# Semaphore ordering in a DLRM tower kernel: Vector-engine table preparation and the reuse of one-hot slots by the look-up matmuls

A Trainium2 kernel in raw Bass, reviewed for correctness before it was run.

## The reference

~~~python
import numpy as np
import jax
import jax.numpy as jnp
def _softmax(x, axis=-1):
    return jax.nn.softmax(x, axis=axis)
def _gelu(x):
    return jax.nn.gelu(x, approximate=True)
def _silu(x):
    return jax.nn.silu(x)
def _sigmoid(x):
    return jax.nn.sigmoid(x)
def _layernorm(x, axis=-1, eps=1e-05):
    m = jnp.mean(x, axis=axis, keepdims=True)
    v = jnp.var(x, axis=axis, keepdims=True)
    return (x - m) / jnp.sqrt(v + eps)
def _scatter_add(tgt, idx, src, axis=0):
    return tgt.at[idx].add(src)
def _segment_sum(src, seg, n):
    return jax.ops.segment_sum(src, seg, n)
kernel_name = 'mk_dlrm_tower_d1_rec_r8_61b547'
def setup_inputs(seed: int=0):
    np.random.seed(seed)
    _w = jnp.asarray
    def _rec_inputs():
        import jax
        import jax.numpy as jnp
        _tk = jax.random.key(seed)
        dense_ctx = jax.random.normal(jax.random.fold_in(_tk, 190), (2048, 16), jnp.float32)
        ids = jnp.stack([jax.random.randint(jax.random.fold_in(_tk, 200 + f), (2048,), 0, v, jnp.int32) for f, v in enumerate([12500, 1000, 12500, 12500, 12500, 1000, 1000, 1250, 12500, 12500, 125000, 12500, 125000, 12500, 12500, 1250, 125000, 12500, 1250, 12500, 12500, 125000, 1250, 1250, 125000, 1250, 1250, 1000, 125000, 12500, 1000, 1250, 1000, 12500, 1250, 1250, 12500, 1250, 1000, 12500])], axis=1)
        tbl_0 = 0.05 * jax.random.normal(jax.random.fold_in(_tk, 500 + 0), (12500, 32), jnp.float32)
        tbl_1 = 0.05 * jax.random.normal(jax.random.fold_in(_tk, 500 + 1), (1000, 32), jnp.float32)
        tbl_2 = 0.05 * jax.random.normal(jax.random.fold_in(_tk, 500 + 2), (12500, 32), jnp.float32)
        tbl_3 = 0.05 * jax.random.normal(jax.random.fold_in(_tk, 500 + 3), (12500, 32), jnp.float32)
        tbl_4 = 0.05 * jax.random.normal(jax.random.fold_in(_tk, 500 + 4), (12500, 32), jnp.float32)
        tbl_5 = 0.05 * jax.random.normal(jax.random.fold_in(_tk, 500 + 5), (1000, 32), jnp.float32)
        tbl_6 = 0.05 * jax.random.normal(jax.random.fold_in(_tk, 500 + 6), (1000, 32), jnp.float32)
        tbl_7 = 0.05 * jax.random.normal(jax.random.fold_in(_tk, 500 + 7), (1250, 32), jnp.float32)
        tbl_8 = 0.05 * jax.random.normal(jax.random.fold_in(_tk, 500 + 8), (12500, 32), jnp.float32)
        tbl_9 = 0.05 * jax.random.normal(jax.random.fold_in(_tk, 500 + 9), (12500, 32), jnp.float32)
        tbl_10 = 0.05 * jax.random.normal(jax.random.fold_in(_tk, 500 + 10), (125000, 32), jnp.float32)
        tbl_11 = 0.05 * jax.random.normal(jax.random.fold_in(_tk, 500 + 11), (12500, 32), jnp.float32)
        tbl_12 = 0.05 * jax.random.normal(jax.random.fold_in(_tk, 500 + 12), (125000, 32), jnp.float32)
        tbl_13 = 0.05 * jax.random.normal(jax.random.fold_in(_tk, 500 + 13), (12500, 32), jnp.float32)
        tbl_14 = 0.05 * jax.random.normal(jax.random.fold_in(_tk, 500 + 14), (12500, 32), jnp.float32)
        tbl_15 = 0.05 * jax.random.normal(jax.random.fold_in(_tk, 500 + 15), (1250, 32), jnp.float32)
        tbl_16 = 0.05 * jax.random.normal(jax.random.fold_in(_tk, 500 + 16), (125000, 32), jnp.float32)
        tbl_17 = 0.05 * jax.random.normal(jax.random.fold_in(_tk, 500 + 17), (12500, 32), jnp.float32)
        tbl_18 = 0.05 * jax.random.normal(jax.random.fold_in(_tk, 500 + 18), (1250, 32), jnp.float32)
        tbl_19 = 0.05 * jax.random.normal(jax.random.fold_in(_tk, 500 + 19), (12500, 32), jnp.float32)
        tbl_20 = 0.05 * jax.random.normal(jax.random.fold_in(_tk, 500 + 20), (12500, 32), jnp.float32)
        tbl_21 = 0.05 * jax.random.normal(jax.random.fold_in(_tk, 500 + 21), (125000, 32), jnp.float32)
        tbl_22 = 0.05 * jax.random.normal(jax.random.fold_in(_tk, 500 + 22), (1250, 32), jnp.float32)
        tbl_23 = 0.05 * jax.random.normal(jax.random.fold_in(_tk, 500 + 23), (1250, 32), jnp.float32)
        tbl_24 = 0.05 * jax.random.normal(jax.random.fold_in(_tk, 500 + 24), (125000, 32), jnp.float32)
        tbl_25 = 0.05 * jax.random.normal(jax.random.fold_in(_tk, 500 + 25), (1250, 32), jnp.float32)
        tbl_26 = 0.05 * jax.random.normal(jax.random.fold_in(_tk, 500 + 26), (1250, 32), jnp.float32)
        tbl_27 = 0.05 * jax.random.normal(jax.random.fold_in(_tk, 500 + 27), (1000, 32), jnp.float32)
        tbl_28 = 0.05 * jax.random.normal(jax.random.fold_in(_tk, 500 + 28), (125000, 32), jnp.float32)
        tbl_29 = 0.05 * jax.random.normal(jax.random.fold_in(_tk, 500 + 29), (12500, 32), jnp.float32)
        tbl_30 = 0.05 * jax.random.normal(jax.random.fold_in(_tk, 500 + 30), (1000, 32), jnp.float32)
        tbl_31 = 0.05 * jax.random.normal(jax.random.fold_in(_tk, 500 + 31), (1250, 32), jnp.float32)
        tbl_32 = 0.05 * jax.random.normal(jax.random.fold_in(_tk, 500 + 32), (1000, 32), jnp.float32)
        tbl_33 = 0.05 * jax.random.normal(jax.random.fold_in(_tk, 500 + 33), (12500, 32), jnp.float32)
        tbl_34 = 0.05 * jax.random.normal(jax.random.fold_in(_tk, 500 + 34), (1250, 32), jnp.float32)
        tbl_35 = 0.05 * jax.random.normal(jax.random.fold_in(_tk, 500 + 35), (1250, 32), jnp.float32)
        tbl_36 = 0.05 * jax.random.normal(jax.random.fold_in(_tk, 500 + 36), (12500, 32), jnp.float32)
        tbl_37 = 0.05 * jax.random.normal(jax.random.fold_in(_tk, 500 + 37), (1250, 32), jnp.float32)
        tbl_38 = 0.05 * jax.random.normal(jax.random.fold_in(_tk, 500 + 38), (1000, 32), jnp.float32)
        tbl_39 = 0.05 * jax.random.normal(jax.random.fold_in(_tk, 500 + 39), (12500, 32), jnp.float32)
        _rk = jax.random.fold_in(_tk, 7)
        W_top1 = 0.0354441 * jax.random.normal(jax.random.fold_in(_tk, 801), (796, 512), jnp.float32)
        W_top2 = 0.0441942 * jax.random.normal(jax.random.fold_in(_tk, 802), (512, 256), jnp.float32)
        W_top3 = 0.0625 * jax.random.normal(jax.random.fold_in(_tk, 803), (256, 1), jnp.float32)
        b_top1 = jnp.zeros((512,), jnp.float32)
        b_top2 = jnp.zeros((256,), jnp.float32)
        return (dense_ctx, ids, tbl_0, tbl_1, tbl_2, tbl_3, tbl_4, tbl_5, tbl_6, tbl_7, tbl_8, tbl_9, tbl_10, tbl_11, tbl_12, tbl_13, tbl_14, tbl_15, tbl_16, tbl_17, tbl_18, tbl_19, tbl_20, tbl_21, tbl_22, tbl_23, tbl_24, tbl_25, tbl_26, tbl_27, tbl_28, tbl_29, tbl_30, tbl_31, tbl_32, tbl_33, tbl_34, tbl_35, tbl_36, tbl_37, tbl_38, tbl_39, W_top1, b_top1, W_top2, b_top2, W_top3)
    dense_ctx, ids, tbl_0, tbl_1, tbl_2, tbl_3, tbl_4, tbl_5, tbl_6, tbl_7, tbl_8, tbl_9, tbl_10, tbl_11, tbl_12, tbl_13, tbl_14, tbl_15, tbl_16, tbl_17, tbl_18, tbl_19, tbl_20, tbl_21, tbl_22, tbl_23, tbl_24, tbl_25, tbl_26, tbl_27, tbl_28, tbl_29, tbl_30, tbl_31, tbl_32, tbl_33, tbl_34, tbl_35, tbl_36, tbl_37, tbl_38, tbl_39, W_top1, b_top1, W_top2, b_top2, W_top3 = _rec_inputs()
    def _L0_rec_setup():
        import jax, jax.numpy as jnp
        import numpy as np
        NUM_FIELDS = 40
        _I_IDX, _J_IDX = np.triu_indices(NUM_FIELDS, k=1)
        key = jax.random.key(seed)
        k1, k2 = jax.random.split(key)
        batch, num_fields, embed_dim = (1024, NUM_FIELDS, 32)
        num_interactions = num_fields * (num_fields - 1) // 2
        embeddings = jax.random.normal(k1, (batch, num_fields, embed_dim), dtype=jnp.float32)
        W = jax.random.normal(k2, (num_interactions, embed_dim, embed_dim), dtype=jnp.float32)
        return {'embeddings': embeddings, 'W': W}
    _L0_rec_all = _L0_rec_setup()
    _L0_rec_in = {k: v for k, v in _L0_rec_all.items() if k in ('W',)}
    del _L0_rec_all
    return {'dense_ctx': dense_ctx, 'ids': ids, 'tbl_0': tbl_0, 'tbl_1': tbl_1, 'tbl_2': tbl_2, 'tbl_3': tbl_3, 'tbl_4': tbl_4, 'tbl_5': tbl_5, 'tbl_6': tbl_6, 'tbl_7': tbl_7, 'tbl_8': tbl_8, 'tbl_9': tbl_9, 'tbl_10': tbl_10, 'tbl_11': tbl_11, 'tbl_12': tbl_12, 'tbl_13': tbl_13, 'tbl_14': tbl_14, 'tbl_15': tbl_15, 'tbl_16': tbl_16, 'tbl_17': tbl_17, 'tbl_18': tbl_18, 'tbl_19': tbl_19, 'tbl_20': tbl_20, 'tbl_21': tbl_21, 'tbl_22': tbl_22, 'tbl_23': tbl_23, 'tbl_24': tbl_24, 'tbl_25': tbl_25, 'tbl_26': tbl_26, 'tbl_27': tbl_27, 'tbl_28': tbl_28, 'tbl_29': tbl_29, 'tbl_30': tbl_30, 'tbl_31': tbl_31, 'tbl_32': tbl_32, 'tbl_33': tbl_33, 'tbl_34': tbl_34, 'tbl_35': tbl_35, 'tbl_36': tbl_36, 'tbl_37': tbl_37, 'tbl_38': tbl_38, 'tbl_39': tbl_39, 'W_top1': W_top1, 'b_top1': b_top1, 'W_top2': W_top2, 'b_top2': b_top2, 'W_top3': W_top3, 'L0_rec_W': _L0_rec_in['W']}
def reference(dense_ctx, ids, tbl_0, tbl_1, tbl_2, tbl_3, tbl_4, tbl_5, tbl_6, tbl_7, tbl_8, tbl_9, tbl_10, tbl_11, tbl_12, tbl_13, tbl_14, tbl_15, tbl_16, tbl_17, tbl_18, tbl_19, tbl_20, tbl_21, tbl_22, tbl_23, tbl_24, tbl_25, tbl_26, tbl_27, tbl_28, tbl_29, tbl_30, tbl_31, tbl_32, tbl_33, tbl_34, tbl_35, tbl_36, tbl_37, tbl_38, tbl_39, W_top1, b_top1, W_top2, b_top2, W_top3, L0_rec_W):
    import jax
    import jax.numpy as jnp
    def _L0_rec_ref(embeddings, W):
        import jax, jax.numpy as jnp
        import numpy as np
        NUM_FIELDS = 40
        _I_IDX, _J_IDX = np.triu_indices(NUM_FIELDS, k=1)
        vi = embeddings[:, _I_IDX, :]
        vj = embeddings[:, _J_IDX, :]
        return jnp.einsum('bke,kef,bkf->bk', vi, W, vj)
    e = jnp.stack([tbl_0[ids[:, 0]], tbl_1[ids[:, 1]], tbl_2[ids[:, 2]], tbl_3[ids[:, 3]], tbl_4[ids[:, 4]], tbl_5[ids[:, 5]], tbl_6[ids[:, 6]], tbl_7[ids[:, 7]], tbl_8[ids[:, 8]], tbl_9[ids[:, 9]], tbl_10[ids[:, 10]], tbl_11[ids[:, 11]], tbl_12[ids[:, 12]], tbl_13[ids[:, 13]], tbl_14[ids[:, 14]], tbl_15[ids[:, 15]], tbl_16[ids[:, 16]], tbl_17[ids[:, 17]], tbl_18[ids[:, 18]], tbl_19[ids[:, 19]], tbl_20[ids[:, 20]], tbl_21[ids[:, 21]], tbl_22[ids[:, 22]], tbl_23[ids[:, 23]], tbl_24[ids[:, 24]], tbl_25[ids[:, 25]], tbl_26[ids[:, 26]], tbl_27[ids[:, 27]], tbl_28[ids[:, 28]], tbl_29[ids[:, 29]], tbl_30[ids[:, 30]], tbl_31[ids[:, 31]], tbl_32[ids[:, 32]], tbl_33[ids[:, 33]], tbl_34[ids[:, 34]], tbl_35[ids[:, 35]], tbl_36[ids[:, 36]], tbl_37[ids[:, 37]], tbl_38[ids[:, 38]], tbl_39[ids[:, 39]]], axis=1)
    z = _L0_rec_ref(e, L0_rec_W)
    z = z.reshape(z.shape[0], -1)
    h = jnp.concatenate([z, dense_ctx], axis=1)
    h = jnp.maximum(h @ W_top1 + b_top1, 0.0)
    h = jnp.maximum(h @ W_top2 + b_top2, 0.0)
    y = h @ W_top3
    return y
_drawn_inputs = setup_inputs
def setup_inputs(seed=0):
    import zlib
    import numpy as np
    out = dict(_drawn_inputs(seed))
    spreads = {'b_top1': (0.0, 0.1), 'b_top2': (0.0, 0.1)}
    factors = {}
    for name, (base, spread) in spreads.items():
        noise = np.random.default_rng([zlib.crc32(name.encode()), seed]).standard_normal(out[name].shape)
        drawn = base * np.exp(spread * noise) if base else spread * noise
        out[name] = jnp.asarray(drawn.astype(out[name].dtype))
    for name, factor in factors.items():
        out[name] = (out[name] * factor).astype(out[name].dtype)
    return out
~~~

## The kernel before

This version failed with a data race:

~~~text
RaceCondition: Single-core race (core 0)
WRITE(z_sb) without proper synchronization with prior op READ(z_sb) which is DVE instruction #2, but this WRITE is only synchronized with DVE instructions through #1.
Prior Instruction I-1721 : DVE TensorTensor wait:S[table_copied]>=2 out=[dt.bfloat16@tables_16_set+256:[[10752, 128], [384, 8], [1, 128]]] in=[dt.float32@z_sb_set+3584:[[6144, 128], [1, 1024]], dt.bfloat16@tables_16_set+128:[[10752, 128], [384, 8], [1, 128]]] op=AluOpType.subtract  update:S[table_split]++1
Current Instruction I-1723 : DVE TensorTensor wait:S[table_copied]>=3 out=[dt.float32@z_sb_set+3584:[[6144, 128], [1, 1280]]] in=[dt.float32@z_sb_set+1024:[[6144, 128], [1, 1280]], dt.bfloat16@tables_16_set+3072:[[10752, 128], [384, 10], [1, 128]]] op=AluOpType.subtract  update:S[table_split]++1
~~~

~~~python
from contextlib import ExitStack
import numpy as np
import concourse.bass as bass
from concourse import mybir
F32 = mybir.dt.float32
I32 = mybir.dt.int32
BF16 = mybir.dt.bfloat16
F16 = mybir.dt.float16
ALU = mybir.AluOpType
ACT = mybir.ActivationFunctionType
P = 128
FIELDS = 40
E = 32
PER = P // E
GROUPS = FIELDS // PER
NB = 512
TILES = NB // P
HOT_GROUPS = 3
GATHERED = list(range(HOT_GROUPS, GROUPS))
TABLE_PARTS = 3
HOT_SLOTS = 3
BURSTS = [(g, c) for c in range(GROUPS) for g in range(c + 1)]
BURST_UNITS = [1 if g == c else 2 for g, c in BURSTS]
BURST_START = [sum(BURST_UNITS[:n]) for n in range(len(BURSTS))]
UNITS = sum(BURST_UNITS)
T_SLOTS = 3
PROD_SLOTS = 6
BATCHES = UNITS // 2
Z_SLOTS = E // PER
Z_BANKS = -(-BATCHES // Z_SLOTS)
Z_RING = 12
E_RING = 14
ROW_SLOTS = 10
H1_TILES = 4
H2_TILES = 2
DENSE_AT = PER * (BATCHES - (Z_BANKS - 1) * Z_SLOTS)
DIAGONAL = [[(0, 1), (1, 2), (0, 3)], [(2, 0), (3, 1), (2, 3)]]
W_PIECES = [(0, 4), (4, 6), (6, 8), (8, 10)]
assert UNITS % 2 == 0
def block_of(g, c):
    return c * (c + 1) // 2 + g
def first_unit(k, b):
    return k * UNITS + BURST_START[b]
def last_unit_with(k, c):
    b = block_of(c, GROUPS - 1)
    return first_unit(k, b) + BURST_UNITS[b] - 1
def item(k, c):
    return k * GROUPS + c
def hot_pieces(k, h, blocks):
    return [("hot", k, h, n) for n in range(blocks[h])]
def layer1_pieces(k, m):
    return [("layer1", k, m, kb) for kb in range(Z_BANKS)]
def layer2_pieces(k, m):
    return [("layer2", k, m, j) for j in range(H1_TILES)]
def layer3_pieces(k):
    return [("layer3", k, j) for j in range(H2_TILES)]
def between(k, chunks, blocks):
    at = {}
    ahead = []
    if k + 1 < chunks:
        for h in range(HOT_GROUPS):
            ahead += hot_pieces(k + 1, h, blocks)
        ahead.append(("turn", k + 1, HOT_GROUPS))
    if k == 0:
        for c in range(HOT_GROUPS + 1, GROUPS):
            at.setdefault(block_of(0, c) - 2, []).append(("turn", 0, c))
        begin = block_of(0, HOT_GROUPS + 1)
        room = len(BURSTS) - begin
        for n, piece in enumerate(ahead):
            at.setdefault(begin + n * room // len(ahead), []).append(piece)
        return settle(at)
    order = layer1_pieces(k - 1, 0) + [("turn", k, 4), ("turn", k, 5)] + layer1_pieces(k - 1, 1)
    order += [("turn", k, 6)] + layer1_pieces(k - 1, 2) + [("turn", k, 7)] + layer1_pieces(k - 1, 3)
    order += [("turn", k, 8)] + layer2_pieces(k - 1, 0) + layer2_pieces(k - 1, 1) + [("turn", k, 9)]
    order += layer3_pieces(k - 1) + ahead
    for n, piece in enumerate(order):
        at.setdefault(n * len(BURSTS) // len(order), []).append(piece)
    return at
def settle(at):
    out, open_hot, held = {}, False, []
    for b in range(len(BURSTS)):
        pieces = []
        for piece in sorted(at.get(b, []), key=lambda s: s[0] != "turn"):
            if piece[0] == "turn":
                held.append(piece)
        if not open_hot:
            pieces += held
            held = []
        for piece in at.get(b, []):
            if piece[0] == "hot":
                pieces.append(piece)
                open_hot = not piece[-1] == LAST_BLOCK[piece[2]]
        if not open_hot:
            pieces += held
            held = []
        out[b] = pieces
    assert not held
    return out
LAST_BLOCK = {}
def steps_of(chunks, blocks):
    for h in range(HOT_GROUPS):
        LAST_BLOCK[h] = blocks[h] - 1
    steps = []
    for h in range(HOT_GROUPS):
        steps += hot_pieces(0, h, blocks)
    steps.append(("turn", 0, HOT_GROUPS))
    reduced = 0
    for k in range(chunks):
        pieces = between(k, chunks, blocks)
        for b in range(len(BURSTS)):
            steps.append(("gen", k, b))
            steps += pieces.get(b, [])
            while 2 * reduced + 1 < first_unit(k, b):
                steps.append(("red", reduced))
                reduced += 1
    while reduced < chunks * BATCHES:
        steps.append(("red", reduced))
        reduced += 1
    k = chunks - 1
    steps += [("layer1", k, m, kb) for kb in range(Z_BANKS) for m in range(H1_TILES)]
    steps += layer2_pieces(k, 0) + layer2_pieces(k, 1) + layer3_pieces(k)
    hots = [n for n, s in enumerate(steps) if s[0] == "hot"]
    out = [("one_hot", *steps[n][1:]) for n in hots[:HOT_SLOTS - 1]]
    ahead = {n: ("one_hot", *steps[later][1:]) for n, later in zip(hots, hots[HOT_SLOTS - 1:])}
    for n, step in enumerate(steps):
        out.append(step)
        if n in ahead:
            out.append(ahead[n])
    return out
def use_of(step):
    kind, k = step[:2]
    if kind == "turn":
        return ("e", k, step[2]), True, True
    if kind == "hot":
        return ("e", k, step[2]), step[3] == 0, step[3] == LAST_BLOCK[step[2]]
    if kind == "layer1":
        return ("h1", k, step[2]), step[3] == 0, step[3] == Z_BANKS - 1
    if kind == "layer2":
        return ("h2", k, step[2]), step[3] == 0, step[3] == H1_TILES - 1
    if kind == "layer3":
        return ("y", k, 0), step[2] == 0, step[2] == H2_TILES - 1
    return None, False, False
def tower_kernel(nc, idx_lay, tables, w_lay, w1_lay, b1, w2, b2, w3, dense_t, ident_in, select_in, hot_ids,
                 hot_tables, row_numbers, field_blocks, out):
    batch = dense_t.shape[1]
    chunks = batch // NB
    H1, H2 = w2.shape
    M1, M2 = H1 // P, H2 // P
    GATHER = 16 * PER * TILES
    blocks = [max(field_blocks[h]) for h in range(HOT_GROUPS)]
    block_at = [sum(blocks[:h]) for h in range(HOT_GROUPS)]
    all_blocks = sum(blocks)
    assert M1 == H1_TILES and M2 == H2_TILES
    steps = steps_of(chunks, blocks)
    uses = []
    for step in steps:
        use, _, ends = use_of(step)
        if ends:
            uses.append(use)
    use_no = {use: n for n, use in enumerate(uses)}
    one_hots = [step[1:] for step in steps if step[0] == "one_hot"]
    one_hot_no = {s: n for n, s in enumerate(one_hots)}
    in_tail = {("h1", chunks - 1, m): m for m in range(M1)} | {("h2", chunks - 1, m): M1 + m for m in range(M2)}
    items = [(k, c) for k in range(chunks) for c in GATHERED]
    item_no = {kc: n for n, kc in enumerate(items)}
    hot_ids_16 = nc.dram_tensor("hot_ids_16", [chunks, HOT_GROUPS * PER * NB], F16, kind="Internal").ap()
    out_v = out.rearrange("(k b) o -> k o b", b=NB)
    dense_v = dense_t.rearrange("d (k b) -> k d b", b=NB)
    dense_rows = dense_t.shape[0]
    with ExitStack() as ctx:
        def sb(name, shape, dt=F32):
            return ctx.enter_context(nc.sbuf_tensor(name, shape, dt))
        def ps(name, shape):
            return ctx.enter_context(nc.psum_tensor(name, shape, F32))
        def sem(name):
            return ctx.enter_context(nc.semaphore(name))
        w_sb = sb("w_sb", [P, len(BURSTS), P])
        e_t = sb("e_t", [P, E_RING, NB])
        rows = sb("rows", [P, ROW_SLOTS, TILES, P])
        prod = sb("prod", [P, PROD_SLOTS, 2, NB])
        z_sb = sb("z_sb", [P, Z_RING, NB])
        w1_sb = sb("w1_sb", [P, Z_BANKS, H1])
        w2_sb = sb("w2_sb", [P, M1, H2])
        w3_sb = sb("w3_sb", [P, M2])
        b1_sb = sb("b1_sb", [P, M1])
        b2_sb = sb("b2_sb", [P, M2])
        h1_sb = sb("h1_sb", [P, M1, NB])
        h2_sb = sb("h2_sb", [P, M2, NB])
        y_sb = sb("y_sb", [1, NB])
        idx = sb("idx", [P, batch // P, FIELDS], I32)
        ident = sb("ident", [P, P])
        select = sb("select", [P, 2 * E - PER])
        tables_16 = sb("tables_16", [P, all_blocks, TABLE_PARTS, PER, E], BF16)
        row_number = sb("row_number", [P, max(blocks)])
        hot_sb = sb("hot_sb", [P, HOT_GROUPS * PER, NB], F16)
        one_hot = sb("one_hot", [P, HOT_SLOTS, PER, NB], BF16)
        hot_cols = HOT_GROUPS * PER * batch // P
        ids_raw = sb("ids_raw", [P, hot_cols], I32)
        ids_half = sb("ids_half", [P, hot_cols], F16)
        z_flat = z_sb[:, :, :].rearrange("p s b -> p (s b)")
        table_cols = PER * E
        assert 2 * max(blocks) * table_cols + sum(blocks) * table_cols <= Z_RING * NB
        tables_raw = z_flat[:, 0:all_blocks * table_cols].rearrange("p (v f) -> p v f", f=table_cols)
        rest_at = all_blocks * table_cols
        tables_rest = z_flat[:, rest_at:rest_at + max(blocks) * table_cols].rearrange("p (v f) -> p v f", f=table_cols)
        table_parts = tables_16[:, :, :, :, :].rearrange("p v s f e -> p s v (f e)")
        t_ps = ps("t_ps", [P, 2 * T_SLOTS, NB])
        z_ps = ps("z_ps", [P, NB])
        x_ps = ps("x_ps", [P, NB])
        idx_loaded = sem("idx_loaded")
        selects_loaded = sem("selects_loaded")
        w_loaded = [sem(f"w_loaded{n}") for n in range(len(W_PIECES))]
        consts = sem("consts")
        hot_ids_raw = sem("hot_ids_raw")
        tables_loaded = [sem(f"tables_loaded{h}") for h in range(HOT_GROUPS)]
        numbers_loaded = sem("numbers_loaded")
        table_copied = sem("table_copied")
        table_split = sem("table_split")
        ids_halved = sem("ids_halved")
        ids_kept = sem("ids_kept")
        hot_ids_loaded = sem("hot_ids_loaded")
        one_hot_made = sem("one_hot_made")
        looked_up = sem("looked_up")
        gathered = [sem(f"gathered{s}") for s in range(ROW_SLOTS)]
        x_made = sem("x_made")
        x_taken = sem("x_taken")
        gen_done = sem("gen_done")
        mult_done = sem("mult_done")
        red_done = sem("red_done")
        z_read = sem("z_read")
        dense_loaded = sem("dense_loaded")
        stored = sem("stored")
        CONSTS = 16 * 5
        block = ctx.enter_context(nc.Block())
        def bank_of(use):
            return t_ps[:, in_tail[use], :] if use in in_tail else x_ps[:, :]
        def e_slot(k, c):
            return item(k, c) % E_RING
        @block.sync
        def _(sp):
            sp.dma_start(idx[:, :, :], idx_lay).then_inc(idx_loaded, 16)
            for n, (first, last) in enumerate(W_PIECES):
                a, b = block_of(0, first), block_of(0, last)
                sp.dma_start(w_sb[:, a:b, :], w_lay[:, a:b, :]).then_inc(w_loaded[n], 16)
                if n == 0:
                    sp.wait_ge(ids_halved, 1)
                    sp.dma_start(hot_ids_16.rearrange("k n -> (k n)").rearrange("(p n) -> p n", p=P),
                                 ids_half[:, :]).then_inc(ids_kept, 16)
                    sp.wait_ge(ids_kept, 16)
                    sp.dma_start(hot_sb[:, :, :], hot_ids_16[0].unsqueeze(0).broadcast_to(
                        [P, HOT_GROUPS * PER * NB]).rearrange("p (f b) -> p f b", b=NB)).then_inc(hot_ids_loaded, 16)
            sp.dma_start(w1_sb[:, :, :], w1_lay).then_inc(consts, 16)
            sp.dma_start(b1_sb[:, :], b1).then_inc(consts, 16)
            sp.dma_start(b2_sb[:, :], b2).then_inc(consts, 16)
            sp.dma_start(w3_sb[:, :], w3).then_inc(consts, 16)
            sp.dma_start(w2_sb[:, :, :], w2.rearrange("(m p) n -> p m n", p=P)).then_inc(consts, 16)
            for step in steps:
                kind, k = step[:2]
                if kind == "one_hot" and step[2:] == (HOT_GROUPS - 1, blocks[-1] - 1) and k + 1 < chunks:
                    sp.wait_ge(one_hot_made, one_hot_no[step[1:]] + 1)
                    sp.dma_start(hot_sb[:, :, :], hot_ids_16[k + 1].unsqueeze(0).broadcast_to(
                        [P, HOT_GROUPS * PER * NB]).rearrange("p (f b) -> p f b", b=NB)).then_inc(hot_ids_loaded, 16)
                elif kind == "red" and step[1] % BATCHES == BATCHES - 1:
                    chunk = step[1] // BATCHES
                    bank = chunk * Z_BANKS + Z_BANKS - 1
                    sp.wait_ge(z_read, bank + 1)
                    sp.dma_start(z_sb[DENSE_AT:DENSE_AT + dense_rows, bank % Z_RING, :],
                                 dense_v[chunk]).then_inc(dense_loaded, 16)
                elif kind == "layer3" and step[2] == M2 - 1:
                    sp.wait_ge(x_taken, use_no["y", k, 0] + 1)
                    sp.dma_start(out_v[k], y_sb[:, :]).then_inc(stored, 16)
            sp.wait_ge(stored, chunks * 16)
        @block.gpsimd
        def _(pool):
            pool.wait_ge(idx_loaded, 16)
            for n, (k, c) in enumerate(items):
                slot = n % ROW_SLOTS
                if n >= ROW_SLOTS:
                    pool.wait_ge(x_made, use_no["e", *items[n - ROW_SLOTS]] + 1)
                for t in range(TILES):
                    for f in range(PER):
                        pool.indirect_dma_start(
                            out=rows[:, slot, t, E * f:E * f + E], out_offset=None,
                            in_=tables[PER * c + f],
                            in_offset=bass.IndirectOffsetOnAxis(
                                ap=idx[:, k * TILES + t, PER * c + f:PER * c + f + 1], axis=0),
                        ).then_inc(gathered[slot], 16)
        @block.scalar
        def _(act):
            act.dma_start(ids_raw[:, :], hot_ids).then_inc(hot_ids_raw, 16)
            for h in range(HOT_GROUPS):
                at = slice(block_at[h], block_at[h] + blocks[h])
                act.dma_start(tables_raw[:, at, :], hot_tables[:, at, :]).then_inc(tables_loaded[h], 16)
                if h == 0:
                    act.dma_start(row_number[:, :], row_numbers).then_inc(numbers_loaded, 16)
                    act.dma_start(ident[:, :], ident_in).then_inc(selects_loaded, 16)
                    act.dma_start(select[:, :], select_in).then_inc(selects_loaded, 16)
            act.wait_ge(hot_ids_raw, 16)
            nc.scalar.copy(ids_half[:, :], ids_raw[:, :]).then_inc(ids_halved, 1)
            for h in range(HOT_GROUPS):
                at = slice(block_at[h], block_at[h] + blocks[h])
                act.wait_ge(tables_loaded[h], 16)
                nc.scalar.copy(table_parts[:, 0, at], tables_raw[:, at, :]).then_inc(table_copied, 1)
                act.wait_ge(table_split, 2 * h + 1)
                nc.scalar.copy(table_parts[:, 1, at], tables_rest[:, 0:blocks[h], :]).then_inc(table_copied, 1)
            for step in steps:
                kind, k = step[:2]
                use, _, ends = use_of(step)
                if ends:
                    act.wait_ge(x_made, use_no[use] + 1)
                if kind in ("turn", "hot") and ends:
                    c = step[2]
                    if item(k, c) >= E_RING:
                        before = divmod(item(k, c) - E_RING, GROUPS)
                        act.wait_ge(mult_done, last_unit_with(*before) + 1)
                    nc.scalar.copy(e_t[:, e_slot(k, c), :], x_ps[:, :]).then_inc(x_taken, 1)
                elif kind == "layer1" and ends:
                    m = step[2]
                    if k == 0 and m == 0:
                        act.wait_ge(consts, CONSTS)
                    nc.scalar.activation(h1_sb[:, m, :], bank_of(use), ACT.Relu,
                                         bias=b1_sb[:, m:m + 1]).then_inc(x_taken, 1)
                elif kind == "layer2" and ends:
                    m = step[2]
                    nc.scalar.activation(h2_sb[:, m, :], bank_of(use), ACT.Relu,
                                         bias=b2_sb[:, m:m + 1]).then_inc(x_taken, 1)
                elif kind == "layer3" and ends:
                    if k:
                        act.wait_ge(stored, k * 16)
                    nc.scalar.copy(y_sb[:, :], x_ps[0:1, :]).then_inc(x_taken, 1)
                elif kind == "red":
                    chunk, r = divmod(step[1], BATCHES)
                    if r % Z_SLOTS == Z_SLOTS - 1 or r == BATCHES - 1:
                        bank = chunk * Z_BANKS + r // Z_SLOTS
                        act.wait_ge(red_done, step[1] + 1)
                        if bank >= Z_RING:
                            act.wait_ge(x_made, use_no["h1", (bank - Z_RING) // Z_BANKS, M1 - 1] + 1)
                        elif bank == 0:
                            act.wait_ge(table_split, 2 * HOT_GROUPS)
                        nc.scalar.copy(z_sb[:, bank % Z_RING, :], z_ps[:, :]).then_inc(z_read, 1)
        @block.vector
        def _(dve):
            for h in range(HOT_GROUPS):
                at = slice(block_at[h], block_at[h] + blocks[h])
                dve.wait_ge(table_copied, 2 * h + 1)
                nc.vector.tensor_tensor(tables_rest[:, 0:blocks[h], :], tables_raw[:, at, :], table_parts[:, 0, at],
                                        ALU.subtract).then_inc(table_split, 1)
                dve.wait_ge(table_copied, 2 * h + 2)
                nc.vector.tensor_tensor(table_parts[:, 2, at], tables_rest[:, 0:blocks[h], :], table_parts[:, 1, at],
                                        ALU.subtract).then_inc(table_split, 1)
            dve.wait_ge(numbers_loaded, 16)
            for step in steps:
                kind, k = step[:2]
                if kind == "one_hot":
                    _, _, h, n = step
                    number = one_hot_no[step[1:]]
                    if h == 0 and n == 0:
                        dve.wait_ge(hot_ids_loaded, 16 * (k + 1))
                    if number >= HOT_SLOTS:
                        dve.wait_ge(looked_up, number - HOT_SLOTS + 1)
                    used = sum(b > n for b in field_blocks[h])
                    nc.vector.tensor_scalar(one_hot[:, number % HOT_SLOTS, 0:used, :],
                                            hot_sb[:, PER * h:PER * h + used, :], row_number[:, n:n + 1], None,
                                            op0=ALU.is_equal).then_inc(one_hot_made, 1)
                elif kind == "gen":
                    b = step[2]
                    g, c = BURSTS[b]
                    if BURST_START[b] == 0 or BURSTS[b - 1][1] != c:
                        dve.wait_ge(x_taken, use_no["e", k, c] + 1)
                    for u in range(first_unit(k, b), first_unit(k, b) + BURST_UNITS[b]):
                        dve.wait_ge(gen_done, u + 1)
                        if u >= PROD_SLOTS:
                            dve.wait_ge(red_done, (u - PROD_SLOTS) // 2 + 1)
                        at = 2 * (u % T_SLOTS)
                        nc.vector.tensor_tensor(
                            prod[:, u % PROD_SLOTS, :, :], t_ps[:, at:at + 2, :],
                            e_t[:, e_slot(k, c), :].unsqueeze(1).broadcast_to([P, 2, NB]),
                            ALU.mult).then_inc(mult_done, 1)
        @block.tensor
        def _(pe):
            def open_bank(use):
                n = use_no[use]
                if use in in_tail:
                    pe.wait_ge(mult_done, chunks * UNITS)
                elif n > 0:
                    pe.wait_ge(x_taken, max(m for m, u in enumerate(uses[:n]) if u not in in_tail) + 1)
            def look_up(step):
                _, k, h, n = step
                use, first, ends = use_of(step)
                if first:
                    open_bank(use)
                    if k == 0:
                        pe.wait_ge(table_split, 2 * h + 2)
                number = one_hot_no[step[1:]]
                pe.wait_ge(one_hot_made, number + 1)
                used = sum(b > n for b in field_blocks[h])
                for part in range(TABLE_PARTS):
                    for f in range(used):
                        mm = nc.tensor.matmul(x_ps[E * f:E * f + E, :], tables_16[:, block_at[h] + n, part, f, :],
                                              one_hot[:, number % HOT_SLOTS, f, :],
                                              start=(n == 0 and part == 0),
                                              stop=(n == field_blocks[h][f] - 1 and part == TABLE_PARTS - 1))
                mm.then_inc(looked_up, 1)
                if ends:
                    pe.wait_ge(looked_up, number + 1)
                    pe.sem_inc(x_made, 1)
            def turn(step):
                _, k, c = step
                use, _, _ = use_of(step)
                open_bank(use)
                slot, rounds = item_no[k, c] % ROW_SLOTS, item_no[k, c] // ROW_SLOTS
                pe.wait_ge(gathered[slot], (rounds + 1) * GATHER)
                for t in range(TILES):
                    mm = nc.tensor.transpose(x_ps[:, t * P:(t + 1) * P], rows[:, slot, t, :], ident[:, :])
                mm.then_inc(x_made, 1)
            def gen(k, b):
                g, c = BURSTS[b]
                u = first_unit(k, b)
                if k == 0:
                    for n, (first, _) in enumerate(W_PIECES):
                        if b == block_of(0, first):
                            pe.wait_ge(w_loaded[n], 16)
                if g == c:
                    pe.wait_ge(x_taken, use_no["e", k, c] + 1)
                if u >= T_SLOTS:
                    pe.wait_ge(mult_done, u - T_SLOTS + 1)
                at = 2 * (u % T_SLOTS)
                if g == c:
                    for half in range(2):
                        part = slice(P // 2 * half, P // 2 * half + P // 2)
                        mm = nc.tensor.matmul(t_ps[:, at + half, :], w_sb[part, b, :], e_t[part, e_slot(k, g), :],
                                              start=True, stop=True)
                    mm.then_inc(gen_done, 1)
                    return
                for r in range(PER):
                    if r == 2:
                        mm.then_inc(gen_done, 1)
                        if u + 1 >= T_SLOTS:
                            pe.wait_ge(mult_done, u + 1 - T_SLOTS + 1)
                        at = 2 * ((u + 1) % T_SLOTS)
                    part = slice(E * r, E * r + E)
                    mm = nc.tensor.matmul(t_ps[:, at + r % 2, :], w_sb[part, b, :], e_t[part, e_slot(k, g), :],
                                          start=True, stop=True)
                mm.then_inc(gen_done, 1)
            def red(n):
                chunk, r = divmod(n, BATCHES)
                s = r % Z_SLOTS
                if s == 0 and n > 0:
                    pe.wait_ge(z_read, chunk * Z_BANKS + r // Z_SLOTS)
                pe.wait_ge(mult_done, 2 * n + 2)
                for q in range(PER):
                    u = 2 * n + q // 2
                    mm = nc.tensor.matmul(z_ps[E * q:E * q + E, :], select[:, E - PER - PER * s:2 * E - PER - PER * s],
                                          prod[:, u % PROD_SLOTS, q % 2, :],
                                          start=(s == 0), stop=(s == Z_SLOTS - 1 or r == BATCHES - 1))
                mm.then_inc(red_done, 1)
            def layer1(step):
                _, k, m, kb = step
                use, first, ends = use_of(step)
                if first:
                    open_bank(use)
                    if k == 0 and m == 0:
                        pe.wait_ge(consts, CONSTS)
                bank = k * Z_BANKS + kb
                if m == 0:
                    pe.wait_ge(z_read, bank + 1)
                    if kb == Z_BANKS - 1:
                        pe.wait_ge(dense_loaded, 16 * (k + 1))
                into = bank_of(use)
                for q in range(PER):
                    mm = nc.tensor.matmul(into[E * q:E * q + E, :], w1_sb[:, kb, m * P + E * q:m * P + E * q + E],
                                          z_sb[:, bank % Z_RING, :], start=first, stop=ends)
                if ends:
                    mm.then_inc(x_made, 1)
            def layer2(step):
                _, k, m, j = step
                use, first, ends = use_of(step)
                if first:
                    open_bank(use)
                pe.wait_ge(x_taken, use_no["h1", k, j] + 1)
                into = bank_of(use)
                for q in range(PER):
                    mm = nc.tensor.matmul(into[E * q:E * q + E, :], w2_sb[:, j, m * P + E * q:m * P + E * q + E],
                                          h1_sb[:, j, :], start=first, stop=ends)
                if ends:
                    mm.then_inc(x_made, 1)
            def layer3(step):
                _, k, j = step
                use, first, ends = use_of(step)
                if first:
                    open_bank(use)
                pe.wait_ge(x_taken, use_no["h2", k, j] + 1)
                mm = nc.tensor.matmul(x_ps[0:1, :], w3_sb[:, j:j + 1], h2_sb[:, j, :], start=first, stop=ends)
                if ends:
                    mm.then_inc(x_made, 1)
            pe.wait_ge(selects_loaded, 2 * 16)
            for step in steps:
                kind = step[0]
                if kind == "hot":
                    look_up(step)
                elif kind == "turn":
                    turn(step)
                elif kind == "gen":
                    gen(step[1], step[2])
                elif kind == "red":
                    red(step[1])
                elif kind == "layer1":
                    layer1(step)
                elif kind == "layer2":
                    layer2(step)
                elif kind == "layer3":
                    layer3(step)
def kernel(**inputs):
    import concourse.bacc as bacc
    from concourse.bass_utils import run_bass_kernel_spmd
    nc = bacc.Bacc("TRN2", target_bir_lowering=False, num_devices=1)
    arrays = {}
    def give(name, a):
        a = np.ascontiguousarray(a)
        arrays[name] = a
        return nc.dram_tensor(name, a.shape, mybir.dt.from_np(a.dtype), kind="ExternalInput").ap()
    def pair(i, j):
        return i * FIELDS - i * (i + 1) // 2 + j - i - 1
    def columns(name):
        return np.asarray(inputs[name]).reshape(-1, P).T
    table_rows = [inputs[f"tbl_{f}"].shape[0] for f in range(FIELDS)]
    hot = sorted(range(FIELDS), key=lambda f: table_rows[f])[:HOT_GROUPS * PER]
    hot = [f for h in range(HOT_GROUPS) for f in sorted(hot[PER * h:PER * h + PER], key=lambda f: -table_rows[f])]
    order = hot + [f for f in range(FIELDS) if f not in hot]
    field_blocks = [[-(-table_rows[f] // P) for f in hot[PER * h:PER * h + PER]] for h in range(HOT_GROUPS)]
    blocks = [max(b) for b in field_blocks]
    w = np.asarray(inputs["L0_rec_W"])
    w_top1 = np.asarray(inputs["W_top1"])
    w_lay = np.zeros((P, len(BURSTS), PER, E), w.dtype)
    w1_lay = np.zeros((P, Z_BANKS, w_top1.shape[1]), w_top1.dtype)
    def place(b, tile, source, target):
        i, j = order[source], order[target]
        w_pair = w[pair(i, j)] if i < j else w[pair(j, i)].T
        at, slot = source % PER * E, target % PER
        w_lay[at:at + E, b, slot, :] = w_pair
        n = 2 * BURST_START[b] + tile
        r, q = divmod(n, PER)
        w1_lay[E * q + PER * (r % Z_SLOTS) + slot, r // Z_SLOTS] = w_top1[pair(min(i, j), max(i, j))]
    for b, (g, c) in enumerate(BURSTS):
        if g < c:
            for r in range(PER):
                for slot in range(PER):
                    place(b, r, PER * g + r, PER * c + slot)
        else:
            for tile, edges in enumerate(DIAGONAL):
                for source, target in edges:
                    place(b, tile, PER * c + source, PER * c + target)
    pairs = w.shape[0]
    dense = np.asarray(inputs["dense_ctx"])
    w1_lay[DENSE_AT:DENSE_AT + dense.shape[1], -1] = w_top1[pairs:]
    select = np.zeros((P, 2 * E - PER), np.float32)
    select[np.arange(P), E - PER + np.arange(P) // E] = 1.0
    ids_all = np.asarray(inputs["ids"])[:, order]
    idx_lay = ids_all.reshape(-1, P, FIELDS).transpose(1, 0, 2)
    hot_tables = np.zeros((P, sum(blocks), PER, E), np.asarray(inputs["tbl_0"]).dtype)
    for n, f in enumerate(hot):
        h, place_in = divmod(n, PER)
        table = np.zeros((blocks[h] * P, E), hot_tables.dtype)
        table[:table_rows[f]] = np.asarray(inputs[f"tbl_{f}"])
        at = sum(blocks[:h])
        hot_tables[:, at:at + blocks[h], place_in, :] = table.reshape(blocks[h], P, E).transpose(1, 0, 2)
    hot_ids = ids_all[:, 0:len(hot)].reshape(-1, NB, len(hot)).transpose(0, 2, 1).reshape(P, -1)
    row_numbers = (np.arange(max(blocks))[None, :] * P + np.arange(P)[:, None]).astype(np.float32)
    tables = [None if f in hot else give(f"tbl_{f}", inputs[f"tbl_{f}"]) for f in order]
    args = [
        give("w_lay", w_lay.reshape(P, len(BURSTS), P)), give("w1_lay", w1_lay), give("b1_lay", columns("b_top1")),
        give("W_top2", inputs["W_top2"]), give("b2_lay", columns("b_top2")), give("w3_lay", columns("W_top3")),
        give("dense_t", dense.T), give("ident_lay", np.eye(P, dtype=np.float32)),
        give("select_lay", select), give("hot_ids", hot_ids),
        give("hot_tables", hot_tables.reshape(P, sum(blocks), PER * E)), give("row_numbers", row_numbers),
    ]
    idx_in = give("idx_lay", idx_lay)
    batch = inputs["ids"].shape[0]
    out = nc.dram_tensor("y", (batch, 1), F32, kind="ExternalOutput").ap()
    tower_kernel(nc, idx_in, tables, *args, field_blocks, out)
    r = run_bass_kernel_spmd(nc, [arrays], core_ids=[0])
    return r.results[0]["y"]
~~~

## The change

The change orders the Vector engine's own table-splitting subtractions with waits on `table_split`, so that the shared `tables_rest` scratch is not rewritten while an earlier subtraction still reads it. It also retires the separate `pe.sem_inc` on `x_made`: the last matmul of a look-up now increments `x_made` itself, and every other block increments `looked_up`. `looked_up_to` and the new branch in the one-hot step choose the matching semaphore and count before a one-hot slot is used again.

~~~diff
--- before.py
+++ after.py
@@ -159,8 +159,9 @@
             uses.append(use)
     use_no = {use: n for n, use in enumerate(uses)}
     one_hots = [step[1:] for step in steps if step[0] == "one_hot"]
     one_hot_no = {s: n for n, s in enumerate(one_hots)}
+    looked_up_to = {s: sum(o[2] < blocks[o[1]] - 1 for o in one_hots[:n + 1]) for n, s in enumerate(one_hots)}
     in_tail = {("h1", chunks - 1, m): m for m in range(M1)} | {("h2", chunks - 1, m): M1 + m for m in range(M2)}
     items = [(k, c) for k in range(chunks) for c in GATHERED]
     item_no = {kc: n for n, kc in enumerate(items)}
     hot_ids_16 = nc.dram_tensor("hot_ids_16", [chunks, HOT_GROUPS * PER * NB], F16, kind="Internal").ap()
@@ -342,11 +343,14 @@
         def _(dve):
             for h in range(HOT_GROUPS):
                 at = slice(block_at[h], block_at[h] + blocks[h])
                 dve.wait_ge(table_copied, 2 * h + 1)
+                if h:
+                    dve.wait_ge(table_split, 2 * h)
                 nc.vector.tensor_tensor(tables_rest[:, 0:blocks[h], :], tables_raw[:, at, :], table_parts[:, 0, at],
                                         ALU.subtract).then_inc(table_split, 1)
                 dve.wait_ge(table_copied, 2 * h + 2)
+                dve.wait_ge(table_split, 2 * h + 1)
                 nc.vector.tensor_tensor(table_parts[:, 2, at], tables_rest[:, 0:blocks[h], :], table_parts[:, 1, at],
                                         ALU.subtract).then_inc(table_split, 1)
             dve.wait_ge(numbers_loaded, 16)
             for step in steps:
@@ -356,9 +360,13 @@
                     number = one_hot_no[step[1:]]
                     if h == 0 and n == 0:
                         dve.wait_ge(hot_ids_loaded, 16 * (k + 1))
                     if number >= HOT_SLOTS:
-                        dve.wait_ge(looked_up, number - HOT_SLOTS + 1)
+                        _, old_h, old_n = old = one_hots[number - HOT_SLOTS]
+                        if old_n == blocks[old_h] - 1:
+                            dve.wait_ge(x_made, use_no["e", old[0], old_h] + 1)
+                        else:
+                            dve.wait_ge(looked_up, looked_up_to[old])
                     used = sum(b > n for b in field_blocks[h])
                     nc.vector.tensor_scalar(one_hot[:, number % HOT_SLOTS, 0:used, :],
                                             hot_sb[:, PER * h:PER * h + used, :], row_number[:, n:n + 1], None,
                                             op0=ALU.is_equal).then_inc(one_hot_made, 1)
@@ -399,12 +407,12 @@
                         mm = nc.tensor.matmul(x_ps[E * f:E * f + E, :], tables_16[:, block_at[h] + n, part, f, :],
                                               one_hot[:, number % HOT_SLOTS, f, :],
                                               start=(n == 0 and part == 0),
                                               stop=(n == field_blocks[h][f] - 1 and part == TABLE_PARTS - 1))
-                mm.then_inc(looked_up, 1)
                 if ends:
-                    pe.wait_ge(looked_up, number + 1)
-                    pe.sem_inc(x_made, 1)
+                    mm.then_inc(x_made, 1)
+                else:
+                    mm.then_inc(looked_up, 1)
             def turn(step):
                 _, k, c = step
                 use, _, _ = use_of(step)
                 open_bank(use)
~~~

## The check

The check is the build for the chip, then a run in the instruction-level simulator with its race detector on. The run must end, and the outputs must be finite and agree with the reference within bounds. The ways it can end:

A. it passes
B. a data race: two accesses to the same memory (SBUF, PSUM or DRAM) that nothing orders, a PSUM bank conflict among them
C. a semaphore race: a wait that different increments can meet, or an increment or clear that is not ordered with a wait and can change what the wait sees
D. deadlock or hang: instructions wait on each other for ever, whether the build finds the cycle, the simulator stops, or the run times out
E. NaN or inf turns up in an output or on the way
F. wrong values: finite, but they differ from the reference by more than the check allows
G. a read of memory that was never written or still holds another tile's data, or an access out of bounds
H. the build refuses the kernel: no space, an operand or instruction that the hardware rules do not allow, or a check of the builder such as low-precision accumulation
I. the chip stops the program with an error

## The review, before the run

The inputs give `blocks = [8, 10, 10]`, 28 hot pieces per chunk, 55 bursts and 100 units per chunk, over 4 chunks.

**Table split.** For h=1 the write of `tables_rest` now follows `dve.wait_ge(table_split, 2 * h)`, so the reported read by Vector instruction 2 is covered. `wait_ge(table_split, 2 * h + 1)` covers the read after write. ScalarE's read of `tables_rest` is covered by `table_copied >= 2h+2`. Each semaphore has a single incrementing engine. Safe.

**z_sb reuse.** Bank 0 waits for `table_split >= 6`, and Vector instruction 6 itself waited for `table_copied >= 6`. Every raw and rest access is therefore finished. Safe.

**one_hot slots.** One-hot steps are emitted in hot order.
- A non-ending predecessor is matched by `looked_up_to[old]`. For example, number 28 waits on piece 25 with count 24.
- An ending predecessor is matched by `x_made`, at `use_no + 1`.
- TensorE increments each semaphore in program order. Safe.

**hot_sb reload.** SP waits for `one_hot_made >= 28`. The Vector engine waits for `hot_ids_loaded >= 32`. Safe.

**x_ps, t_ps, z_ps.** These take 1 + 6 + 1 = 8 banks. `open_bank` waits on `x_taken`, `t_ps` is guarded by `mult_done` and `gen_done`, and `z_ps` by `z_read` and `red_done`. The look-up accumulates in a separate 32-partition quadrant per field, so the start flags do not clear each other under the zero-region rule on the Trainium skill's PSUM page. Safe.

**rows and gathered.** There are 16 gathers of 16 each, which is 256 = `GATHER`. Slot reuse waits on `x_made`. Safe.

**Numerics and layout.** Ids up to 1249 are exact in fp16. Three bf16 parts restore the fp32 table value. Padding rows are zero, and `select` places row 32q+4s+slot as `w1_lay` expects. Safe.

**Step order in chunk 0** deserves the least trust. `between(0, ...)` puts `("turn", 0, c)` at burst `block_of(0, c) - 2`, and spreads chunk 1's 28 hot pieces plus one turn from burst 10 at `begin + n * 45 // 29`. `settle` then holds any turn while a hot group is open on `x_ps`.
- Hot group 0 of chunk 1 has pieces n=0..7 at bursts 10, 11, 13, 14, 16, 17, 19 and 20. It stays open until burst 20.
- The turn for c=5 belongs at burst 13. It is held and released after gen 20.
- Bursts of c=5 start at burst 15. There the Vector engine executes `dve.wait_ge(x_taken, use_no["e", k, c] + 1)`. The uses are e(0,0) to e(0,4), then e(1,0), then e(0,5), so this waits for 7.
- TensorE reaches turn 5 only after gens 15 to 20. Burst 15 holds units 25 and 26, and burst 16 holds units 27 and 28.
- Gen 16's second half needs `pe.wait_ge(mult_done, u + 1 - T_SLOTS + 1)` with u=27, which is 26. That requires the multiply of unit 25, the one the Vector engine is withholding.

TensorE waits for the Vector engine's multiply of unit 25. The Vector engine waits for ScalarE's copy of e(0,5). ScalarE waits for `x_made` from hot group 0 and then turn 5, both later in TensorE's stream. With three `t_ps` slots TensorE cannot run far enough ahead. No other engine can break this cycle.

The same pattern recurs for c=7: its turn is due at burst 26 and held to 36, while its bursts start at 28.

The earlier version had this order too, but its race came during table preparation, long before burst 15. Nothing found between that point and burst 16 is unordered. Only z bank 0 has been evacuated by then, and `prod` reuse is covered by `red_done`.

Chances: A 3%, B 6%, C 2%, D 86%, E 0.5%, F 1%, G 0.5%, H 0.5%, I 0.5%.

Forecast: D

## The result

The version deadlocked.

~~~text
DeadlockException: Deadlock detected!
simulate(): machine quiescent with 52 timeline(s) still parked — deadlock:
  core 0 I-1491: parked on SemWait { wait: SyncWait { sync_type: semaphore, id: 133, ant_name: Some("red_done"), wait_mode: sem_ge_imm, wait_value: Some(16), wait_reg: None }, receive_overhead_ns: 8 }
  core 0 I-1493: parked on DeviceAcquire { device: Engine { engine: Activation, component: WAIT_STAGE }, role: OTHER, parts: DeviceParts { mask: 65535, mode: 0 } }
  core 0 I-1495: parked on DeviceAcquire { device: Engine { engine: Activation, component: WAIT_STAGE }, role: OTHER, parts: DeviceParts { mask: 65535, mode: 0 } }
  core 0 I-1497: parked on DeviceAcquire { device: Engine { engine: Activation, component: WAIT_STAGE }, role: OTHER, parts: DeviceParts { mask: 65535, mode: 0 } }
  core 0 I-1499: parked on DeviceAcquire { device: Engine { engine: Activation, component: WAIT_STAGE }, role: OTHER, parts: DeviceParts { mask: 65535, mode: 0 } }
  core 0 I-1501: parked on DeviceAcquire { device: Engine { engine: Activation, component: WAIT_STAGE }, role: OTHER, parts: DeviceParts { mask: 65535, mode: 0 } }
  core 0 I-1503: parked on DeviceAcquire { device: Engine { engine: Activation, component: WAIT_STAGE }, role: OTHER, parts: DeviceParts { mask: 65535, mode: 0 } }
  core 0 I-1505: parked on DeviceAcquire { device: Engine { engine: Activation, component: WAIT_STAGE }, role: OTHER, parts: DeviceParts { mask: 65535, mode: 0 } }
  core 0 I-1507: parked on DeviceAcquire { device: Engine { engine: Activation, component: WAIT_STAGE }, role: OTHER, parts: DeviceParts { mask: 65535, mode: 0 } }
  core 0 I-1515: parked on DeviceAcquire { device: Engine { engine: Activation, component: ISSUE_QUEUE }, role: OTHER, parts: DeviceParts { mask: 65535, mode: 0 } }
  core 0 I-1879: parked on SemWait { wait: SyncWait { sync_type: semaphore, id: 130, ant_name: Some("x_taken"), wait_mode: sem_ge_imm, wait_value: Some(7), wait_reg: None }, receive_overhead_ns: 11 }
  core 0 I-3764: parked on DeviceAcquire { device: Engine { engine: PE, component: WAIT_STAGE }, role: OTHER, parts: DeviceParts { mask: 65535, mode: 0 } }
  core 0 I-3764: parked on SemWait { wait: SyncWait { sync_type: semaphore, id: 132, ant_name: Some("mult_done"), wait_mode: sem_ge_imm, wait_value: Some(26), wait_reg: None }, receive_overhead_ns: 29 }
  core 0 I-3765: parked on DeviceAcquire { device: Engine { engine: PE, component: WAIT_STAGE }, role: OTHER, parts: DeviceParts { mask: 65535, mode: 0 } }
~~~

## The repair

A later version passed the same check. Against the failing version:

~~~diff
--- before.py
+++ after.py
@@ -56,46 +56,30 @@
     return [("layer3", k, j) for j in range(H2_TILES)]
 def between(k, chunks, blocks):
     at = {}
-    ahead = []
-    if k + 1 < chunks:
-        for h in range(HOT_GROUPS):
-            ahead += hot_pieces(k + 1, h, blocks)
-        ahead.append(("turn", k + 1, HOT_GROUPS))
     if k == 0:
-        for c in range(HOT_GROUPS + 1, GROUPS):
-            at.setdefault(block_of(0, c) - 2, []).append(("turn", 0, c))
-        begin = block_of(0, HOT_GROUPS + 1)
-        room = len(BURSTS) - begin
-        for n, piece in enumerate(ahead):
-            at.setdefault(begin + n * room // len(ahead), []).append(piece)
-        return settle(at)
-    order = layer1_pieces(k - 1, 0) + [("turn", k, 4), ("turn", k, 5)] + layer1_pieces(k - 1, 1)
-    order += [("turn", k, 6)] + layer1_pieces(k - 1, 2) + [("turn", k, 7)] + layer1_pieces(k - 1, 3)
-    order += [("turn", k, 8)] + layer2_pieces(k - 1, 0) + layer2_pieces(k - 1, 1) + [("turn", k, 9)]
-    order += layer3_pieces(k - 1) + ahead
-    for n, piece in enumerate(order):
-        at.setdefault(n * len(BURSTS) // len(order), []).append(piece)
+        turns = {c: block_of(0, c) - 2 for c in range(HOT_GROUPS + 1, GROUPS)}
+        for c, b in turns.items():
+            at.setdefault(b, []).append(("turn", 0, c))
+        for h, c in zip(range(HOT_GROUPS), range(GROUPS - 1 - HOT_GROUPS, GROUPS - 1)):
+            begin, room = turns[c] + 1, turns[c + 1] - turns[c] - 1
+            for n, piece in enumerate(hot_pieces(1, h, blocks)):
+                at.setdefault(begin + n * room // blocks[h], []).append(piece)
+        at.setdefault(len(BURSTS) - 4, []).append(("turn", 1, HOT_GROUPS))
+        return at
+    plan = [(layer1_pieces(k - 1, 0), 0, 6), ([("turn", k, 4), ("turn", k, 5)], 7, 7),
+            (layer1_pieces(k - 1, 1), 7, 12), (layer1_pieces(k - 1, 2), 13, 18), ([("turn", k, 6)], 18, 18),
+            (layer1_pieces(k - 1, 3), 19, 24), ([("turn", k, 7)], 25, 25), ("hot", 0, 25, 29),
+            (layer2_pieces(k - 1, 0), 30, 32), ([("turn", k, 8)], 33, 33), (layer2_pieces(k - 1, 1), 33, 35),
+            ("hot", 1, 36, 42), ([("turn", k, 9)], 42, 42), (layer3_pieces(k - 1), 43, 44), ("hot", 2, 45, 52),
+            ([("turn", k + 1, HOT_GROUPS)], 53, 53)]
+    for entry in plan:
+        pieces, first, last = entry[0], *entry[-2:]
+        if pieces == "hot":
+            pieces = hot_pieces(k + 1, entry[1], blocks)
+        if pieces[0][1] < chunks:
+            for n, piece in enumerate(pieces):
+                at.setdefault(first + n * (last + 1 - first) // len(pieces), []).append(piece)
     return at
-def settle(at):
-    out, open_hot, held = {}, False, []
-    for b in range(len(BURSTS)):
-        pieces = []
-        for piece in sorted(at.get(b, []), key=lambda s: s[0] != "turn"):
-            if piece[0] == "turn":
-                held.append(piece)
-        if not open_hot:
-            pieces += held
-            held = []
-        for piece in at.get(b, []):
-            if piece[0] == "hot":
-                pieces.append(piece)
-                open_hot = not piece[-1] == LAST_BLOCK[piece[2]]
-        if not open_hot:
-            pieces += held
-            held = []
-        out[b] = pieces
-    assert not held
-    return out
 LAST_BLOCK = {}
 def steps_of(chunks, blocks):
     for h in range(HOT_GROUPS):
~~~

## Why

**The fault.** In chunk 0, `between` and `settle` place a turn later than the bursts that need it. These lines are the same before and after the change. The earlier run stopped in table preparation and never got this far.

`between(0, ...)` puts the turn of column c at `block_of(0, c) - 2`, which is burst 13 for c=5. It also spreads 29 `ahead` pieces over 45 bursts with `begin + n * room // len(ahead)`, starting at burst 10. Hot group 0 of chunk 1 has 8 pieces, at bursts 10, 11, 13, 14, 16, 17, 19 and 20.

While a hot group accumulates in `x_ps`, `settle` holds every turn (`if not open_hot:`). Turn 5 is therefore released after the last piece at burst 20. Column 5 starts at burst 15.

**The order on each engine.**
- TensorE: gen 15 (units 25, 26), gen 16 (units 27, 28), later gen 19, `red` 15, gen 20, the last piece of hot group 0, then turn 5.
- VectorE: the multiplies of units 0 to 24, then the first multiply of burst 15.
- ScalarE: the z bank 1 copy at `red` 15, then the copy of e(1,0), then the copy of e(0,5).

The uses run e(0,0) to e(0,4), e(1,0), e(0,5), so e(0,5) has index 6. Before unit 25, VectorE executes `dve.wait_ge(x_taken, use_no["e", k, c] + 1)`, a wait for 7. The tool shows `x_taken` with value 7.

TensorE passes gen 15, which needs `mult_done` 23 and 24. The first half of gen 16 needs 25, and units 0 to 24 supply that. Its second half executes `pe.wait_ge(mult_done, u + 1 - T_SLOTS + 1)` with u=27, a wait for 26. The tool shows `mult_done` with value 26.

So TensorE waits, in gen 16, for VectorE's multiply of unit 25. VectorE waits for ScalarE's copy of e(0,5). That copy needs turn 5, which comes after gen 16 in TensorE's stream.

ScalarE is stopped even earlier, at the bank 1 copy, which needs `red_done` 16. `red` 15 follows gen 19, and by count TensorE has issued only reductions 0 to 11. Without that wait ScalarE would still lack `x_made` from the pieces after gen 20.

The same holding delays turn 7 (due at 26, released at 36, column starts at 28). It also delays turn 9 (due at 43, released at 51, column starts at 45). No run reached these.

**The repair.** It fits each hot group into the gap between two turns: `begin, room = turns[c] + 1, turns[c + 1] - turns[c] - 1`. Group 0 takes bursts 20 to 25, between turns 6 (19) and 7 (26). Group 1 takes 27 to 33, between turns 7 and 8 (34). Group 2 takes 35 to 42, before turn 9 (43).

No turn falls inside an open group, so `settle` has nothing to hold and is deleted. Each turn listed in `turns` (chunk 0, columns 4 to 9) stands two bursts before its column. This removes the cycle itself; no wait was dropped.

The `plan` list for later chunks replaces a proportional spread that never passed through `settle`. It has no part in this deadlock, which arose in chunk 0. Whether the old spread would have run to the end is not settled.

The reviewed change did its own work. The run got past table preparation without the race, and its `looked_up` and `x_made` rewrite does not enter the cycle.

## On a chip

Yes: the cycle consists only of semaphore waits in in-order engine programs, so by the code the chip would wait for ever too. The Trainium skill's page on debugging hangs lists an unsatisfiable set of semaphore waits as a cause of a kernel-level hang, which would end as an execution timeout. No chip run is shown.

## The review in hindsight

The forecast was right. The deciding step was to compute the burst of each piece in unchanged scheduling code, instead of stopping at the lines of the diff. That gave turn 5 after burst 20 and column 5 from burst 15. Two counts then closed the cycle, `x_taken` 7 and `mult_done` 26, and the tool printed both.

One step is inexact: "ScalarE waits for `x_made` from hot group 0 and then turn 5". ScalarE was parked earlier, on `red_done` 16. Its stream has the z bank 1 copy at `red` 15, after gen 19, ahead of the copies of e(1,0) and e(0,5). The `while 2 * reduced + 1 < first_unit(k, b)` loop shows that place: 31 < 33 first holds at burst 19. The cycle is unchanged, since `red` 15 also lies behind gen 16 on TensorE.

The review names c=7 as a recurrence; c=9 is another by the same count.

## What to carry to other kernels

When one list of steps drives several in-order engines, compute for each operand the step that produces it and the first step that consumes it. Then compare the gap with the number of slots that let the producer run ahead; here three `t_ps` slots could not bridge the six bursts 15 to 20 (11 units). A routine that postpones steps to protect a shared accumulator bank needs a check that none moves past its consumer. After a race early in a program is repaired, trace the unchanged code behind it, because the failed run may never have reached it.
